# A change to a kernel

A Trainium2 kernel in raw Bass. Each change is traced through the code before it is run; then its result is given, and at the end why.

## The inputs

From the reference program:

~~~python
kernel_name = 'mk_rec_standalone_d1_rec_r8_f21417'
_drawn_inputs = setup_inputs
def setup_inputs(seed: int=0):
    np.random.seed(seed)
    _w = jnp.asarray
    def _rec_inputs():
        import jax
        import jax.numpy as jnp
        _rk = jax.random.key(seed)
        r_user_item_matrix = jax.random.uniform(jax.random.fold_in(_rk, 1), (2048, 750), jnp.float32, 0.0, 1)
        r_user_emb = -2.51807e-05 + 0.0199885 * jax.random.normal(jax.random.fold_in(_rk, 2), (2048, 64), jnp.float32)
        return (r_user_item_matrix, r_user_emb)
    r_user_item_matrix, r_user_emb = _rec_inputs()
    def _L0_rec_setup():
        import jax, jax.numpy as jnp
        import numpy as np
        U, I, F, H = (1000, 750, 128, 64)
        key = jax.random.key(seed)
        ks = jax.random.split(key, 7)
        return {'user_item_matrix': jax.random.uniform(ks[0], (U, I), dtype=jnp.float32), 'item_feature_matrix': jax.random.normal(ks[1], (I, F), dtype=jnp.float32), 'user_emb': jax.random.normal(ks[2], (U, H), dtype=jnp.float32) * 0.02, 'feat_w': jax.random.normal(ks[3], (F, H), dtype=jnp.float32) * (1.0 / np.sqrt(F)), 'feat_b': jax.random.normal(ks[4], (H,), dtype=jnp.float32) * 0.01, 'gcn_w': jax.random.normal(ks[5], (H, H), dtype=jnp.float32) * (1.0 / np.sqrt(H)), 'gcn_b': jax.random.normal(ks[6], (H,), dtype=jnp.float32) * 0.01}
    _L0_rec_all = _L0_rec_setup()
    _L0_rec_in = {k: v for k, v in _L0_rec_all.items() if k in ('item_feature_matrix', 'feat_w', 'feat_b', 'gcn_w', 'gcn_b')}
    del _L0_rec_all
    return {'r_user_item_matrix': r_user_item_matrix, 'r_user_emb': r_user_emb, 'L0_rec_item_feature_matrix': _L0_rec_in['item_feature_matrix'], 'L0_rec_feat_w': _L0_rec_in['feat_w'], 'L0_rec_feat_b': _L0_rec_in['feat_b'], 'L0_rec_gcn_w': _L0_rec_in['gcn_w'], 'L0_rec_gcn_b': _L0_rec_in['gcn_b']}
def setup_inputs(seed=0):
    import zlib
    import numpy as np
    out = dict(_drawn_inputs(seed))
    spreads = {}
    factors = {}
    for name, (base, spread) in spreads.items():
        noise = np.random.default_rng([zlib.crc32(name.encode()), seed]).standard_normal(out[name].shape)
        drawn = base * np.exp(spread * noise) if base else spread * noise
        out[name] = jnp.asarray(drawn.astype(out[name].dtype))
    for name, factor in factors.items():
        out[name] = (out[name] * factor).astype(out[name].dtype)
    return out
~~~

## The kernel

This version passes the check below.

~~~python
from contextlib import ExitStack
import concourse.bass as bass
from concourse import mybir
def lightgcn_scores(
    nc: bass.Bass,
    ratings: bass.AP,
    user_emb: bass.AP,
    user_emb_T: bass.AP,
    item_feat_T: bass.AP,
    small: bass.AP,
    scores: bass.AP,
):
    f32, f32r = mybir.dt.float32, mybir.dt.float32r
    ALU, ACT, AX = mybir.AluOpType, mybir.ActivationFunctionType, mybir.AxisListType
    P = 128
    USERS, ITEMS = ratings.shape
    H = user_emb.shape[1]
    TILES = USERS // P
    CHUNKS = 6
    IC = ITEMS // CHUNKS
    HALF = ITEMS // 2
    HPAD = HALF + 1
    UNITS = 4
    UW = USERS // UNITS // 2
    LOADS = [(0, 1), (1, 1)] + [(t, 2) for t in range(2, TILES, 2)]
    NL = len(LOADS)
    EG = 4
    E_AFTER = [1, 3, 4, 5]
    FLOOR = 1e-8
    R_dram = ratings.rearrange("(p t) i -> p t i", p=P)
    E_dram = user_emb.rearrange("(p t) h -> p t h", p=P)
    Y_dram = scores.rearrange("(p t) i -> p t i", p=P)
    def load_of(tile):
        return next(n for n, (t, k) in enumerate(LOADS) if t <= tile < t + k)
    def du_column(tile):
        return tile // 2 % 2 * (TILES // 2) + tile // 4 * 2 + tile % 2
    with ExitStack() as ctx:
        def sb(name, shape, dt=f32):
            return ctx.enter_context(nc.sbuf_tensor(name, shape, dt))
        def sem(name):
            return ctx.enter_context(nc.semaphore(name))
        R = sb("R", [P, TILES, ITEMS])
        RT = sb("RT", [IC, CHUNKS, USERS])
        Y = sb("Y", [P, TILES, ITEMS])
        S = sb("S", [P, small.shape[1]])
        E = sb("E", [P, TILES, H])
        ET = sb("ET", [P, UNITS, UW])
        FT = sb("FT", [P, ITEMS])
        WD = sb("WD", [P, P])
        ident, WW, fwT = S[:, 0:P], S[:, P:2 * P], S[0:H, 2 * P:3 * P]
        gb, fb = S[:, 3 * P:3 * P + 1], S[0:H, 3 * P + 1:3 * P + 2]
        FW = sb("FW", [P, 2 * H])
        X = sb("X", [IC, CHUNKS, H])
        half_neg = sb("half_neg", [P, TILES])
        rsum = sb("rsum", [P, TILES])
        rdeg = sb("rdeg", [P, TILES])
        du = sb("du", [P, TILES])
        duE = sb("duE", [P, TILES, H])
        csum = sb("csum", [IC, CHUNKS, NL])
        cdeg = sb("cdeg", [IC, CHUNKS])
        cdeg1 = sb("cdeg1", [IC, CHUNKS])
        di = sb("di", [IC, CHUNKS])
        diX = sb("diX", [IC, CHUNKS, 2, H])
        DU = sb("DU", [P, UNITS, UW])
        DI = sb("DI", [P, 2, HALF])
        duT = sb("duT", [TILES, P])
        duET = sb("duET", [P, UNITS, UW])
        AG = sb("AG", [P, 2, HALF])
        us = sb("us", [P, 2, UW])
        ub = sb("ub", [P, UW])
        vs = sb("vs", [P, 2, HALF])
        UO = sb("UO", [P, UNITS, 2, UW], f32r)
        Vh = sb("Vh", [P, 2, HPAD], f32r)
        Vl = sb("Vl", [P, 2, HPAD], f32r)
        PB = [ctx.enter_context(nc.psum_tensor(f"PB{i}", [P, 2, 512], f32)) for i in range(4)]
        s_load = [sem(f"s_load{n}") for n in range(NL)]
        s_small, s_feat, s_ET = (sem(f"s_{n}") for n in ("small", "feat", "ET"))
        s_E = [sem(f"s_E{a}") for a in range(TILES // EG)]
        s_wd0, s_wd, s_exp, s_pads = sem("s_wd0"), sem("s_wd"), sem("s_exp"), sem("s_pads")
        s_fw_mm, s_fw, s_x_mm, s_x = (sem(f"s_{n}") for n in ("fw_mm", "fw", "x_mm", "x"))
        s_rsum, s_rdeg, s_du, s_duE = (sem(f"s_{n}") for n in ("rsum", "rdeg", "du", "duE"))
        s_T, s_RT = sem("s_T"), sem("s_RT")
        s_cdeg, s_di, s_diX = sem("s_cdeg"), sem("s_di"), sem("s_diX")
        s_duT_mm, s_duT, s_du_out, s_DU0, s_duET = (sem(f"s_{n}") for n in ("duT_mm", "duT", "du_out", "DU0", "duET"))
        s_DU = sem("s_DU")
        s_DI_mm, s_DI = sem("s_DI_mm"), sem("s_DI")
        s_A, s_AG, s_V = sem("s_A"), [sem("s_AG0"), sem("s_AG1")], sem("s_V")
        s_B, s_us, s_ub = sem("s_B"), sem("s_us"), sem("s_ub")
        s_uhi, s_ulo = ([sem(f"s_{n}{h}") for h in range(2)] for n in ("uhi", "ulo"))
        s_vs, s_vhi, s_vlo = (sem(f"s_{n}") for n in ("vs", "vhi", "vlo"))
        s_C, s_Y, s_stored = sem("s_C"), {"A": sem("s_YA"), "V": sem("s_YV")}, sem("s_stored")
        du_dram = nc.dram_tensor("du_rows", (TILES, P), f32, kind="Internal").ap()
        block = ctx.enter_context(nc.Block())
        MOVERS = ["AA", "AV", "AV", "AV", "AA", "AV", "AV", "AV", "AV", "AV", "AV", "AA", "AV", "AV", "AV", "AV"]
        def moved(t, b):
            engine = MOVERS[t][b]
            return s_Y[engine], "".join(MOVERS)[:2 * t + b + 1].count(engine)
        SCORES = [3, 0, 2] * 4 + [1, 3, 0, 2]
        BEFORE = [[0, 0, 0, 0, 0, 0], [0, 0, 0, 0, 0, 0], [4, 4, 4, 4, 4, 4], [8, 8, 8, 11, 11, 11]]
        @block.sync
        def _(sp):
            sp.dma_start(S[:, :], small).then_inc(s_small, 16)
            for n, (t, k) in enumerate(LOADS):
                sp.dma_start(R[:, t:t + k, :], R_dram[:, t:t + k, :]).then_inc(s_load[n], 16)
                if n == 1:
                    sp.dma_start(FT[:, :], item_feat_T).then_inc(s_feat, 16)
                if n in E_AFTER:
                    a = E_AFTER.index(n)
                    sp.dma_start(E[:, EG * a:EG * a + EG, :], E_dram[:, EG * a:EG * a + EG, :]).then_inc(s_E[a], 16)
            sp.dma_start(ET[:, :, :], user_emb_T.rearrange("p (q n) -> p q n", q=UNITS)).then_inc(s_ET, 16)
            sp.wait_ge(s_duT, 1)
            sp.dma_start(du_dram, duT[:, :]).then_inc(s_du_out, 16)
            sp.wait_ge(s_du_out, 16)
            by_half = du_dram.rearrange("(h q j) p -> h q (j p)", q=UNITS, h=2)
            sp.dma_start(DU[:, 0:1, :],
                         by_half[:, 0:1].unsqueeze(1).to_broadcast([2, H, 1, UW])).then_inc(s_DU0, 16)
            sp.dma_start(DU[:, 1:UNITS, :],
                         by_half[:, 1:UNITS].unsqueeze(1).to_broadcast([2, H, UNITS - 1, UW])).then_inc(s_DU, 16)
            for t in range(TILES):
                for b in range(2):
                    sp.wait_ge(*moved(t, b))
                sp.dma_start(Y_dram[:, t, :], Y[:, t, :]).then_inc(s_stored, 16)
            sp.wait_ge(s_stored, 16 * TILES)
        def move_scores(engine, eng, copy, t):
            for b in range(2):
                if MOVERS[t][b] == engine:
                    eng.wait_ge(s_C, 2 * t + b + 1)
                    copy(Y[:, t, b * HALF:(b + 1) * HALF], PB[SCORES[t]][:, b, 0:HALF]).then_inc(s_Y[engine], 1)
        @block.scalar
        def _(act):
            for g, (t, k) in enumerate(LOADS):
                for c in range(CHUNKS):
                    act.wait_ge(s_T, CHUNKS * g + c + 1)
                    nc.scalar.activation(RT[:, c, t * P:(t + k) * P], PB[1 + c // 2][0:IC, c % 2, 0:k * P],
                                         ACT.Identity, accum_out=csum[:, c, g:g + 1]).then_inc(s_RT, 1)
            act.wait_ge(s_DI_mm, 1)
            nc.scalar.copy(DI[:, :, :], PB[3][:, :, 0:HALF]).then_inc(s_DI, 1)
            act.wait_ge(s_A, 1)
            nc.scalar.copy(AG[:, 1, :], PB[0][:, 1, 0:HALF]).then_inc(s_AG[1], 1)
            for b in range(2):
                act.wait_ge(s_vs, b + 1)
                nc.scalar.activation(Vh[:, b, 0:HALF], vs[:, b, :], ACT.Identity, bias=gb[:, :]).then_inc(s_vhi, 1)
            for t in range(TILES):
                move_scores("A", act, nc.scalar.copy, t)
        @block.gpsimd
        def _(pool):
            nc.gpsimd.memset(half_neg[:, :], -0.5).then_inc(s_exp, 1)
            nc.gpsimd.memset(WD[:, :], 0.0).then_inc(s_wd0, 1)
            pool.wait_ge(s_small, 16)
            pool.wait_ge(s_wd0, 1)
            for h in range(2):
                b = slice(H * h, H * h + H)
                nc.gpsimd.tensor_copy(WD[b, b], WW[b, b]).then_inc(s_wd, 1)
            pool.wait_ge(s_wd, 2)
            pool.wait_ge(s_exp, 1)
            for n, (t, k) in enumerate(LOADS):
                pool.wait_ge(s_rdeg, n + 1)
                if n >= 1:
                    pool.wait_ge(s_duE, n)
                d = du_column(t)
                nc.gpsimd.tensor_tensor(du[:, d:d + k], rdeg[:, t:t + k], half_neg[:, t:t + k],
                                        ALU.pow).then_inc(s_du, 1)
                pool.wait_ge(s_du, n + 1)
                if t % EG == 0:
                    pool.wait_ge(s_E[t // EG], 16)
                nc.gpsimd.tensor_tensor(duE[:, t:t + k, :], E[:, t:t + k, :],
                                        du[:, d:d + k].unsqueeze(2).to_broadcast([P, k, H]),
                                        ALU.mult).then_inc(s_duE, 1)
            pool.wait_ge(s_duE, NL)
            pool.wait_ge(s_cdeg, 2)
            nc.gpsimd.tensor_tensor(di[:, :], cdeg1[:, :], half_neg[0:IC, 0:CHUNKS], ALU.pow).then_inc(s_di, 1)
            pool.wait_ge(s_di, 1)
            pool.wait_ge(s_ET, 16)
            pool.wait_ge(s_DU0, 16)
            for q in range(UNITS):
                if q == 1:
                    pool.wait_ge(s_DU, 16)
                if q >= 1:
                    pool.wait_ge(s_duET, q)
                nc.gpsimd.tensor_tensor(duET[:, q, :], ET[:, q, :], DU[:, q, :], ALU.mult).then_inc(s_duET, 1)
            pool.wait_ge(s_duET, UNITS)
            for q in range(UNITS):
                pool.wait_ge(s_us, q + 1)
                if q >= 1:
                    pool.wait_ge(s_ulo[1], q)
                bias = gb[H:2 * H, :].to_broadcast([H, UW])
                nc.gpsimd.tensor_tensor(ub[H:2 * H, :], us[H:2 * H, q % 2, :], bias, ALU.add).then_inc(s_ub, 1)
                pool.wait_ge(s_ub, q + 1)
                nc.gpsimd.tensor_tensor(UO[H:2 * H, q, 1, :], us[H:2 * H, q % 2, :], bias,
                                        ALU.add).then_inc(s_uhi[1], 1)
                pool.wait_ge(s_uhi[1], q + 1)
                nc.gpsimd.tensor_tensor(UO[0:H, q, 1, :], ub[H:2 * H, :], UO[H:2 * H, q, 1, :].bitcast(f32),
                                        ALU.subtract).then_inc(s_ulo[1], 1)
        @block.vector
        def _(dve):
            nc.vector.memset(Vh[:, :, HALF:HPAD].bitcast(f32), 0.0).then_inc(s_pads, 1)
            nc.vector.memset(Vl[:, :, HALF:HPAD].bitcast(f32), 0.0).then_inc(s_pads, 1)
            def degrees(n):
                t, k = LOADS[n]
                dve.wait_ge(s_load[n], 16)
                nc.vector.reduce_sum(rsum[:, t:t + k], R[:, t:t + k, :], AX.X).then_inc(s_rsum, 1)
                dve.wait_ge(s_rsum, n + 1)
                nc.vector.tensor_scalar(rdeg[:, t:t + k], rsum[:, t:t + k], 1.0, FLOOR,
                                        ALU.add, ALU.max).then_inc(s_rdeg, 1)
            degrees(0)
            dve.wait_ge(s_fw_mm, 1)
            nc.vector.tensor_copy(FW[:, :], PB[0][:, 0, 0:2 * H]).then_inc(s_fw, 1)
            degrees(1)
            dve.wait_ge(s_fw, 1)
            dve.wait_ge(s_x_mm, 1)
            nc.vector.tensor_tensor(X[:, :, :], PB[0][0:IC, 1, 0:CHUNKS * H].rearrange("p (c h) -> p c h", c=CHUNKS),
                                    FW[0:IC, H:2 * H].unsqueeze(1).to_broadcast([IC, CHUNKS, H]),
                                    ALU.add).then_inc(s_x, 1)
            for n in range(2, NL):
                degrees(n)
            dve.wait_ge(s_duT_mm, 1)
            nc.vector.tensor_copy(duT[:, :], PB[1][0:TILES, 0, 0:P]).then_inc(s_duT, 1)
            dve.wait_ge(s_RT, NL * CHUNKS)
            nc.vector.reduce_sum(cdeg[:, :], csum[:, :, :], AX.X).then_inc(s_cdeg, 1)
            dve.wait_ge(s_cdeg, 1)
            nc.vector.tensor_scalar(cdeg1[:, :], cdeg[:, :], 1.0, FLOOR, ALU.add, ALU.max).then_inc(s_cdeg, 1)
            dve.wait_ge(s_di, 1)
            dve.wait_ge(s_x, 1)
            for a in range(2):
                nc.vector.tensor_tensor(diX[:, :, a, :], X[:, :, :],
                                        di[:, :].unsqueeze(2).to_broadcast([IC, CHUNKS, H]),
                                        ALU.mult).then_inc(s_diX, 1)
            dve.wait_ge(s_A, 1)
            nc.vector.tensor_copy(AG[:, 0, :], PB[0][:, 0, 0:HALF]).then_inc(s_AG[0], 1)
            def user_scaled(q):
                dve.wait_ge(s_B, q + 1)
                if q == 0:
                    dve.wait_ge(s_DU0, 16)
                if q == 1:
                    dve.wait_ge(s_DU, 16)
                if q >= 2:
                    dve.wait_ge(s_uhi[1], q - 1)
                nc.vector.tensor_tensor(us[:, q % 2, :], PB[1][:, q % 2, UW * (q // 2):UW * (q // 2) + UW],
                                        DU[:, q, :], ALU.mult).then_inc(s_us, 1)
            def user_parts(q):
                dve.wait_ge(s_us, q + 1)
                nc.vector.tensor_scalar(UO[0:H, q, 0, :], us[0:H, q % 2, :], gb[0:H, :], None,
                                        ALU.add).then_inc(s_uhi[0], 1)
                dve.wait_ge(s_uhi[0], q + 1)
                nc.vector.scalar_tensor_tensor(out=UO[H:2 * H, q, 0, :], in0=us[0:H, q % 2, :],
                                               scalar=gb[0:H, :], in1=UO[0:H, q, 0, :].bitcast(f32),
                                               op0=ALU.add, op1=ALU.subtract).then_inc(s_ulo[0], 1)
            def item_low(b):
                dve.wait_ge(s_vhi, b + 1)
                nc.vector.scalar_tensor_tensor(out=Vl[:, b, 0:HALF], in0=vs[:, b, :], scalar=gb[:, :],
                                               in1=Vh[:, b, 0:HALF].bitcast(f32),
                                               op0=ALU.add, op1=ALU.subtract).then_inc(s_vlo, 1)
            dve.wait_ge(s_small, 16)
            dve.wait_ge(s_DI, 1)
            for b in range(2):
                dve.wait_ge(s_V, b + 1)
                nc.vector.tensor_tensor(vs[:, b, :], PB[2][:, b, 0:HALF], DI[:, b, :], ALU.mult).then_inc(s_vs, 1)
            for b in range(2):
                item_low(b)
            for t in range(TILES):
                for q in range(UNITS):
                    if BEFORE[q][-1] == t:
                        user_scaled(q)
                        user_parts(q)
                move_scores("V", dve, nc.vector.tensor_copy, t)
        @block.tensor
        def _(pe):
            def transposes(g):
                t, k = LOADS[g]
                pe.wait_ge(s_load[g], 16)
                for c in range(CHUNKS):
                    if g >= 1:
                        pe.wait_ge(s_RT, CHUNKS * (g - 1) + c + 1)
                    for j in range(k):
                        last = nc.tensor.transpose(PB[1 + c // 2][0:IC, c % 2, j * P:(j + 1) * P],
                                                   R[:, t + j, c * IC:(c + 1) * IC], ident)
                    last.then_inc(s_T, 1)
            def aggregate(t):
                pe.wait_ge(s_duE, load_of(t + 1) + 1)
                for b in range(2):
                    if t == 0:
                        pe.wait_ge((s_fw, s_x)[b], 1)
                    for h in range(2):
                        last = nc.tensor.matmul(PB[0][H * h:H * h + H, b, 0:HALF], duE[:, t + h, :],
                                                R[:, t + h, b * HALF:(b + 1) * HALF],
                                                start=(t == 0), stop=(t == TILES - 2))
                if t == TILES - 2:
                    last.then_inc(s_A, 1)
            def propagate(q, chunks):
                out = PB[1][:, q % 2, UW * (q // 2):UW * (q // 2) + UW]
                if q >= 2 and chunks[0] == 0:
                    pe.wait_ge(s_us, q - 1)
                for c in chunks:
                    for h in range(2):
                        u0 = (2 * q + h) * UW
                        nc.tensor.matmul(out[H * h:H * h + H, :], diX[:, c, 0, :], RT[:, c, u0:u0 + UW],
                                         start=(c == 0), stop=False, skip_group_check=True)
                if chunks[-1] == CHUNKS - 1:
                    pe.wait_ge(s_duET, q + 1)
                    nc.tensor.matmul(out, WD[:, :], duET[:, q, :], start=False, stop=True,
                                     skip_group_check=True).then_inc(s_B, 1)
            def score(t):
                q, h, j = t // 4, t // 2 % 2, t % 2
                pe.wait_ge(s_ulo[h], q + 1)
                before = max((u for u in range(t) if SCORES[u] == SCORES[t]), default=None)
                if before is None:
                    if SCORES[t] == 1:
                        pe.wait_ge(s_us, UNITS)
                    elif SCORES[t] == 3:
                        pe.wait_ge(s_DI, 1)
                    elif SCORES[t] == 0:
                        for b in range(2):
                            pe.wait_ge(s_AG[b], 1)
                    else:
                        pe.wait_ge(s_vs, 2)
                for b in range(2):
                    if before is not None:
                        pe.wait_ge(*moved(before, b))
                    for V in (Vh, Vl):
                        if t == 0:
                            pe.wait_ge(s_vhi if V is Vh else s_vlo, b + 1)
                        last = nc.tensor.matmul(PB[SCORES[t]][:, b, 0:HPAD], UO[:, q, h, j * P:(j + 1) * P],
                                                V[:, b, :], start=(V is Vh), stop=(V is Vl))
                    last.then_inc(s_C, 1)
            pe.wait_ge(s_small, 16)
            nc.tensor.matmul(PB[0][:, 0, 0:H], fwT, WW[0:H, 0:H], start=True, stop=True)
            nc.tensor.matmul(PB[0][:, 0, H:2 * H], fb.to_broadcast([H, P]), WW[0:H, 0:H], start=True,
                             stop=True).then_inc(s_fw_mm, 1)
            transposes(0)
            transposes(1)
            pe.wait_ge(s_feat, 16)
            pe.wait_ge(s_fw, 1)
            for c in range(CHUNKS):
                last = nc.tensor.matmul(PB[0][0:IC, 1, c * H:(c + 1) * H], FT[:, c * IC:(c + 1) * IC], FW[:, 0:H],
                                        start=True, stop=True)
            last.then_inc(s_x_mm, 1)
            aggregate(0)
            transposes(2)
            transposes(3)
            aggregate(2)
            transposes(4)
            aggregate(4)
            transposes(5)
            transposes(6)
            aggregate(6)
            transposes(7)
            transposes(8)
            aggregate(8)
            pe.wait_ge(s_du, NL)
            pe.wait_ge(s_RT, CHUNKS * (NL - 1) + 1)
            nc.tensor.transpose(PB[1][0:TILES, 0, 0:P], du[:, :], ident).then_inc(s_duT_mm, 1)
            aggregate(10)
            aggregate(12)
            pe.wait_ge(s_RT, CHUNKS * NL)
            pe.wait_ge(s_di, 1)
            for c in range(CHUNKS):
                at = IC * (c % 3)
                last = nc.tensor.transpose(PB[3][:, c // 3, at:at + IC], di[:, c:c + 1].to_broadcast([IC, P]),
                                           ident[0:IC, 0:IC])
            last.then_inc(s_DI_mm, 1)
            aggregate(14)
            pe.wait_ge(s_diX, 2)
            for c in range(CHUNKS):
                at = IC * (c % 3)
                nc.tensor.matmul(PB[2][:, c // 3, at:at + IC], diX[:, c, :, :].rearrange("p a h -> p (a h)"),
                                 ident[0:IC, 0:IC], start=(c % 3 == 0), stop=False, is_transpose=True,
                                 skip_group_check=True)
            pe.wait_ge(s_duT, 1)
            pe.wait_ge(s_wd, 2)
            for b in range(2):
                pe.wait_ge(s_AG[b], 1)
                nc.tensor.matmul(PB[2][:, b, 0:HALF], WW[:, :], AG[:, b, :], start=False, stop=True,
                                 skip_group_check=True).then_inc(s_V, 1)
            pe.wait_ge(s_pads, 2)
            for t in range(TILES):
                for q in range(UNITS):
                    chunks = [c for c in range(CHUNKS) if BEFORE[q][c] == t]
                    if chunks:
                        propagate(q, chunks)
                score(t)
def kernel(r_user_item_matrix, r_user_emb, L0_rec_item_feature_matrix, L0_rec_feat_w, L0_rec_feat_b,
           L0_rec_gcn_w, L0_rec_gcn_b):
    import numpy as np
    import concourse.bacc as bacc
    from concourse.bass_utils import run_bass_kernel_spmd
    ratings, emb, feats, feat_w, feat_b, gcn_w, gcn_b = (
        np.asarray(a) for a in (r_user_item_matrix, r_user_emb, L0_rec_item_feature_matrix, L0_rec_feat_w,
                                L0_rec_feat_b, L0_rec_gcn_w, L0_rec_gcn_b))
    users, items = ratings.shape
    hidden = emb.shape[1]
    emb_T = emb.reshape(128, 4, 2, 2, hidden).transpose(2, 4, 1, 3, 0).reshape(2 * hidden, users // 2)
    small = np.zeros((128, 3 * 128 + 2), dtype=ratings.dtype)
    small[:, 0:128] = np.eye(128)
    small[:, 128:256] = np.tile(gcn_w, (2, 2))
    small[0:hidden, 256:384] = feat_w.T
    small[:, 384] = np.tile(gcn_b, 2)
    small[0:hidden, 385] = feat_b
    arrays = {"ratings": ratings, "user_emb": emb, "user_emb_T": emb_T, "item_feat_T": feats.T, "small": small}
    arrays = {name: np.ascontiguousarray(a) for name, a in arrays.items()}
    nc = bacc.Bacc("TRN2", target_bir_lowering=False, num_devices=1)
    args = [nc.dram_tensor(name, a.shape, mybir.dt.from_np(a.dtype), kind="ExternalInput").ap()
            for name, a in arrays.items()]
    out = nc.dram_tensor("scores", (users, items), mybir.dt.float32, kind="ExternalOutput").ap()
    lightgcn_scores(nc, *args, out)
    result = run_bass_kernel_spmd(nc, [arrays], core_ids=[0])
    return result.results[0]["scores"]
~~~

## The check

Each version is built for the chip and then run in the instruction-level simulator with its race detector on. The run must end, and the outputs must be finite and agree with the reference within bounds. A version can fail by a data race, a semaphore race, a deadlock, NaN or inf, wrong values, a read of memory that it has not written, or a refusal by the build. The simulator fills memory that was never written with NaN and refuses most reads of bytes that still belong to an earlier tile.

## Change 1, to the kernel above

~~~diff
--- before.py
+++ after.py
@@ -25,6 +25,8 @@
     LOADS = [(0, 1), (1, 1)] + [(t, 2) for t in range(2, TILES, 2)]
     NL = len(LOADS)
     EG = 4
+    FEATURES_AFTER = 4
+    X_AT = 6
     E_AFTER = [1, 3, 4, 5]
     FLOOR = 1e-8
     R_dram = ratings.rearrange("(p t) i -> p t i", p=P)
@@ -91,18 +93,19 @@
         s_C, s_Y, s_stored = sem("s_C"), {"A": sem("s_YA"), "V": sem("s_YV")}, sem("s_stored")
         du_dram = nc.dram_tensor("du_rows", (TILES, P), f32, kind="Internal").ap()
         block = ctx.enter_context(nc.Block())
-        MOVERS = ["AA", "AV", "AV", "AV", "AA", "AV", "AV", "AV", "AV", "AV", "AV", "AA", "AV", "AV", "AV", "AV"]
+        MOVERS = ['AV', 'VA', 'AA', 'AA', 'AV', 'VV', 'AA', 'AV', 'AV', 'AV', 'AA', 'AA', 'AV', 'VV', 'AV', 'AV']
         def moved(t, b):
             engine = MOVERS[t][b]
             return s_Y[engine], "".join(MOVERS)[:2 * t + b + 1].count(engine)
+        PIECES = [1, 1, 1, 2]
         SCORES = [3, 0, 2] * 4 + [1, 3, 0, 2]
-        BEFORE = [[0, 0, 0, 0, 0, 0], [0, 0, 0, 0, 0, 0], [4, 4, 4, 4, 4, 4], [8, 8, 8, 11, 11, 11]]
+        BEFORE = [[0, 0, 0, 0, 0, 0], [0, 0, 0, 0, 0, 0], [3, 3, 3, 3, 3, 3], [11, 11, 11, 11, 11, 11]]
         @block.sync
         def _(sp):
             sp.dma_start(S[:, :], small).then_inc(s_small, 16)
             for n, (t, k) in enumerate(LOADS):
                 sp.dma_start(R[:, t:t + k, :], R_dram[:, t:t + k, :]).then_inc(s_load[n], 16)
-                if n == 1:
+                if n == FEATURES_AFTER:
                     sp.dma_start(FT[:, :], item_feat_T).then_inc(s_feat, 16)
                 if n in E_AFTER:
                     a = E_AFTER.index(n)
@@ -202,23 +205,27 @@
                 dve.wait_ge(s_rsum, n + 1)
                 nc.vector.tensor_scalar(rdeg[:, t:t + k], rsum[:, t:t + k], 1.0, FLOOR,
                                         ALU.add, ALU.max).then_inc(s_rdeg, 1)
+            def features():
+                dve.wait_ge(s_fw, 1)
+                dve.wait_ge(s_x_mm, 1)
+                nc.vector.tensor_tensor(X[:, :, :], PB[3][0:IC, 1, 0:CHUNKS * H].rearrange("p (c h) -> p c h", c=CHUNKS),
+                                        FW[0:IC, H:2 * H].unsqueeze(1).to_broadcast([IC, CHUNKS, H]),
+                                        ALU.add).then_inc(s_x, 1)
             degrees(0)
             dve.wait_ge(s_fw_mm, 1)
             nc.vector.tensor_copy(FW[:, :], PB[0][:, 0, 0:2 * H]).then_inc(s_fw, 1)
-            degrees(1)
-            dve.wait_ge(s_fw, 1)
-            dve.wait_ge(s_x_mm, 1)
-            nc.vector.tensor_tensor(X[:, :, :], PB[0][0:IC, 1, 0:CHUNKS * H].rearrange("p (c h) -> p c h", c=CHUNKS),
-                                    FW[0:IC, H:2 * H].unsqueeze(1).to_broadcast([IC, CHUNKS, H]),
-                                    ALU.add).then_inc(s_x, 1)
-            for n in range(2, NL):
+            for n in range(1, NL):
                 degrees(n)
+                if n == X_AT:
+                    features()
             dve.wait_ge(s_duT_mm, 1)
             nc.vector.tensor_copy(duT[:, :], PB[1][0:TILES, 0, 0:P]).then_inc(s_duT, 1)
             dve.wait_ge(s_RT, NL * CHUNKS)
             nc.vector.reduce_sum(cdeg[:, :], csum[:, :, :], AX.X).then_inc(s_cdeg, 1)
             dve.wait_ge(s_cdeg, 1)
             nc.vector.tensor_scalar(cdeg1[:, :], cdeg[:, :], 1.0, FLOOR, ALU.add, ALU.max).then_inc(s_cdeg, 1)
+            if X_AT >= NL:
+                features()
             dve.wait_ge(s_di, 1)
             dve.wait_ge(s_x, 1)
             for a in range(2):
@@ -239,12 +246,15 @@
                                         DU[:, q, :], ALU.mult).then_inc(s_us, 1)
             def user_parts(q):
                 dve.wait_ge(s_us, q + 1)
-                nc.vector.tensor_scalar(UO[0:H, q, 0, :], us[0:H, q % 2, :], gb[0:H, :], None,
-                                        ALU.add).then_inc(s_uhi[0], 1)
-                dve.wait_ge(s_uhi[0], q + 1)
-                nc.vector.scalar_tensor_tensor(out=UO[H:2 * H, q, 0, :], in0=us[0:H, q % 2, :],
-                                               scalar=gb[0:H, :], in1=UO[0:H, q, 0, :].bitcast(f32),
-                                               op0=ALU.add, op1=ALU.subtract).then_inc(s_ulo[0], 1)
+                w = UW // PIECES[q]
+                for n in range(PIECES[q]):
+                    cols = slice(n * w, n * w + w)
+                    nc.vector.tensor_scalar(UO[0:H, q, 0, cols], us[0:H, q % 2, cols], gb[0:H, :], None,
+                                            ALU.add).then_inc(s_uhi[0], 1)
+                    dve.wait_ge(s_uhi[0], sum(PIECES[:q]) + n + 1)
+                    nc.vector.scalar_tensor_tensor(out=UO[H:2 * H, q, 0, cols], in0=us[0:H, q % 2, cols],
+                                                   scalar=gb[0:H, :], in1=UO[0:H, q, 0, cols].bitcast(f32),
+                                                   op0=ALU.add, op1=ALU.subtract).then_inc(s_ulo[0], 1)
             def item_low(b):
                 dve.wait_ge(s_vhi, b + 1)
                 nc.vector.scalar_tensor_tensor(out=Vl[:, b, 0:HALF], in0=vs[:, b, :], scalar=gb[:, :],
@@ -271,15 +281,17 @@
                 for c in range(CHUNKS):
                     if g >= 1:
                         pe.wait_ge(s_RT, CHUNKS * (g - 1) + c + 1)
+                    if g == X_AT and c == CHUNKS - 1:
+                        pe.wait_ge(s_x, 1)
                     for j in range(k):
                         last = nc.tensor.transpose(PB[1 + c // 2][0:IC, c % 2, j * P:(j + 1) * P],
                                                    R[:, t + j, c * IC:(c + 1) * IC], ident)
                     last.then_inc(s_T, 1)
             def aggregate(t):
                 pe.wait_ge(s_duE, load_of(t + 1) + 1)
+                if t == 0:
+                    pe.wait_ge(s_fw, 1)
                 for b in range(2):
-                    if t == 0:
-                        pe.wait_ge((s_fw, s_x)[b], 1)
                     for h in range(2):
                         last = nc.tensor.matmul(PB[0][H * h:H * h + H, b, 0:HALF], duE[:, t + h, :],
                                                 R[:, t + h, b * HALF:(b + 1) * HALF],
@@ -301,7 +313,10 @@
                                      skip_group_check=True).then_inc(s_B, 1)
             def score(t):
                 q, h, j = t // 4, t // 2 % 2, t % 2
-                pe.wait_ge(s_ulo[h], q + 1)
+                if h == 0:
+                    pe.wait_ge(s_ulo[0], sum(PIECES[:q]) + j * PIECES[q] // 2 + 1)
+                else:
+                    pe.wait_ge(s_ulo[1], q + 1)
                 before = max((u for u in range(t) if SCORES[u] == SCORES[t]), default=None)
                 if before is None:
                     if SCORES[t] == 1:
@@ -322,18 +337,20 @@
                         last = nc.tensor.matmul(PB[SCORES[t]][:, b, 0:HPAD], UO[:, q, h, j * P:(j + 1) * P],
                                                 V[:, b, :], start=(V is Vh), stop=(V is Vl))
                     last.then_inc(s_C, 1)
+            def features():
+                pe.wait_ge(s_feat, 16)
+                pe.wait_ge(s_fw, 1)
+                pe.wait_ge(s_RT, CHUNKS * X_AT)
+                for c in range(CHUNKS):
+                    last = nc.tensor.matmul(PB[3][0:IC, 1, c * H:(c + 1) * H], FT[:, c * IC:(c + 1) * IC], FW[:, 0:H],
+                                            start=True, stop=True)
+                last.then_inc(s_x_mm, 1)
             pe.wait_ge(s_small, 16)
             nc.tensor.matmul(PB[0][:, 0, 0:H], fwT, WW[0:H, 0:H], start=True, stop=True)
             nc.tensor.matmul(PB[0][:, 0, H:2 * H], fb.to_broadcast([H, P]), WW[0:H, 0:H], start=True,
                              stop=True).then_inc(s_fw_mm, 1)
             transposes(0)
             transposes(1)
-            pe.wait_ge(s_feat, 16)
-            pe.wait_ge(s_fw, 1)
-            for c in range(CHUNKS):
-                last = nc.tensor.matmul(PB[0][0:IC, 1, c * H:(c + 1) * H], FT[:, c * IC:(c + 1) * IC], FW[:, 0:H],
-                                        start=True, stop=True)
-            last.then_inc(s_x_mm, 1)
             aggregate(0)
             transposes(2)
             transposes(3)
@@ -341,11 +358,12 @@
             transposes(4)
             aggregate(4)
             transposes(5)
+            features()
+            aggregate(6)
             transposes(6)
-            aggregate(6)
             transposes(7)
+            aggregate(8)
             transposes(8)
-            aggregate(8)
             pe.wait_ge(s_du, NL)
             pe.wait_ge(s_RT, CHUNKS * (NL - 1) + 1)
             nc.tensor.transpose(PB[1][0:TILES, 0, 0:P], du[:, :], ident).then_inc(s_duT_mm, 1)
~~~

### Trace

1. The hunks, in order.
 - Constants: `FEATURES_AFTER = 4` and `X_AT = 6`.
 - `MOVERS` is rewritten, `PIECES = [1, 1, 1, 2]` is new, and `BEFORE` puts q=2 at t=3 and q=3 at t=11.
 - Sync: the FT load goes after load 4.
 - Vector: `features()` holds the X add, now from PB[3] bank 1, placed after `degrees(6)`. `user_parts` is cut into pieces on `s_uhi[0]` and `s_ulo[0]`.
 - Tensor: a `s_x` wait in `transposes(6)`, the `s_x` wait dropped from `aggregate(0)`, and new `s_ulo[0]` counts in `score`. `features()` writes PB[3] bank 1 after `transposes(5)`, and aggregates 6 and 8 run one transpose group earlier.

2. Numbers: LOADS are (0,1), (1,1), (2,2) ... (14,2), so NL=9. CHUNKS=6, IC=125, HALF=375, UW=256. Group g raises `s_T` and `s_RT` to 6g+6.

3. Can the feature matmuls write PB[3] bank 1 while ScalarE still reads it? Chunk c=5 of each group lands in `PB[3]`, bank 1. `pe.wait_ge(s_RT, CHUNKS * X_AT)` waits for 36, which is the c=5 evacuation of group 5. Groups 0 to 5 precede it on the queue, and ACT is strict FIFO. ScalarE returns to that bank only at `s_T` 42. The width is 6*64=384 fp32, within one bank of 512. Closed.

4. Can a later write overtake the VectorE read of X? In `transposes(6)`, c=4 writes PB[3] bank 0, a different bank. For c=5, `g == X_AT and c == CHUNKS - 1` waits for `s_x` 1 before bank 1 is written. The read covers partitions 0:125, columns 0:384, all written by the six matmuls and gated by `s_x_mm`. Each has `start=True`; clearing bits leaves earlier columns' data, as the Trainium skill's PSUM page states, and none accumulates. Both banks are kept apart.

5. Does dropping `s_x` from `aggregate(0)` expose PB[0] bank 1? The X matmuls no longer go there, so `start=(t == 0)` is that bank's first write. Bank 0 was read by the FW copy, and `pe.wait_ge(s_fw, 1)` now precedes both banks. h=0 and h=1 cover partitions 0:64 and 64:128, so their zero regions are disjoint quadrants. Nothing is lost with the removed wait.

6. Operands of the features: FW is guarded by `s_fw` on both engines, and FT by `s_feat` 16, its only DMA, issued after load 4 without any wait in front. X is read for diX after `s_x` 1. `if X_AT >= NL` is false, so X is added once.

7. Does the new order form a cycle? VectorE passes degrees 0 to 6 on loads alone (plus `s_fw_mm`), then waits for `s_x_mm`. TensorE before features needs `s_duE` of 2, 3 and 4 (aggregates 0, 2, 4), which need `s_rdeg` up to 4; those are given. `s_RT` 36 needs only ScalarE. Then `aggregate(6)` needs `s_duE` 5 and `aggregate(8)` needs 6, from degrees 4 and 5, already past. The `s_x` wait comes after `s_x_mm` on the PE queue. GpSimd needs E quarters at t=0,4,8,12; each is loaded by the SP queue without a wait. No cycle.

8. Moved aggregates: R tiles 6,7 are load 4 and tiles 8,9 load 5. `transposes(4)` and `transposes(5)` have already waited for those loads. The duT transpose still waits for `s_du` 9 and `s_RT` 49, the c=0 evacuation of group 8 in PB[1] bank 0. Fine.

9. Pieces: q=0,1,2 raise `s_uhi[0]` to 1,2,3. q=3 has w=128 and waits for 3+0+1=4, then 5, each just incremented by the same piece. `s_ulo[0]` goes 1,2,3,4,5. Does `score` ask for the right value? q=0, j=1: `1*1//2`=0, so 1. q=2: 3 for both j. q=3, j=0: 4; j=1: 3+1+1=5. The columns read, `j * P:(j + 1) * P`, are exactly piece j, high and low rows. GpSimd uses only the index 1 semaphores, so no other waiter holds an old count. Operand starts stay at partitions 0 and 64, and both SBUF inputs start at 0.

10. BEFORE, q=2 at t=3: output is PB[1] bank 0, columns 256:512, after `s_us` 1, so the q=0 read of that bank is over before `start` clears it. q=1 lives in bank 1. q=3 at t=11 waits for `s_us` 2 and uses bank 1. The us slots: `user_scaled(2)` waits for `s_uhi[1]` 1 and `user_scaled(3)` for 2, after GpSimd's last read of the slot; the VectorE readers of the slot are covered by VectorE's own waits in between: `user_parts(1)` waits for `s_us` 2 and `user_parts(2)` for 3, each raised by a VectorE instruction issued after the slot's last VectorE read. Ordered.

11. Who needs q=2? `score(8)` needs `s_ulo[0]` 3, given by VectorE at t=3. `score(12)` takes PB[1], waits for `s_us` 4 and `s_ulo[0]` 4; VectorE gives both at t=11, after V moves for t≤10 whose scores precede. `propagate(3)` is before `score(11)`, so `s_B` 4 does not depend on it. No wait in either direction closes a loop.

12. MOVERS: 16 two-letter entries. `moved` counts in t,b order, the order each engine issues. `score(3)`, PB[3], waits for A1 and V1. `score(4)`, PB[0], waits for V2 and A2 from 'VA'. `score(8)`, PB[2], waits for V4 and V5 from tile 5. `score(13)` waits on tile 9's A and V. Could VectorE's tile 3 work block `score(3)`? V1 was issued at t=0, so no. `score(5)` needs A3, A4, whose `s_C` 5, 6 come from `score(2)`. Each bank has one mover, and its wait precedes reuse. The stores wait for both halves.

13. Weighing: the riskiest access is the reuse of PB[3] bank 1 for the features, closed by the `s_RT` 36 wait before and the `s_x` wait at c=5 after. The split of q=3 is matched by its counts 4 and 5. No fault was found on any schedule, so the forecast is that the version passes.

Verdict before the run: it passes the check (chance of passing: 94 in 100).

### Result

The version passed the check.

## Why change 1 passed

A near version failed with a data race:

~~~text
PsumBankConflict: PSUM bank conflict (core 0): PE WRITE(PB3) and the earlier DVE READ(PB3) both use PSUM bank 7, partitions 0-31, and nothing orders them: the earlier instruction is DVE instruction #25 and engine PE is only synchronized with DVE instructions through #24.
Prior Instruction I-428 : DVE TensorTensor wait:S[s_x_mm]>=1 out=[dt.float32@X_set:[[384, 125], [1, 384]]] in=[dt.float32@PB3_set+512:[[1024, 125], [1, 384]], dt.float32@FW_set+64:[[128, 125], [0, 6], [1, 64]]] op=AluOpType.add  update:S[s_x]++1
[cut]
~~~

From that version to this one (the hunks that bear on the fault; 3 others are left out):

~~~diff
--- before.py
+++ after.py
@@ -26,6 +26,6 @@
     NL = len(LOADS)
     EG = 4
-    FEATURES_AFTER = 8
-    X_AT = 9
+    FEATURES_AFTER = 4
+    X_AT = 6
     E_AFTER = [1, 3, 4, 5]
     FLOOR = 1e-8
@@ -352,4 +359,5 @@
             aggregate(4)
             transposes(5)
+            features()
             aggregate(6)
             transposes(6)
@@ -357,5 +365,4 @@
             aggregate(8)
             transposes(8)
-            features()
             pe.wait_ge(s_du, NL)
             pe.wait_ge(s_RT, CHUNKS * (NL - 1) + 1)
~~~

The most fragile place is PB[3] bank 1. TensorE now puts the feature matmuls there, VectorE reads them once for X, and TensorE then reuses the bank.

Here `X_AT = 6`. In `transposes(6)` the line `if g == X_AT and c == CHUNKS - 1: pe.wait_ge(s_x, 1)` stands before the c=5 write to that bank. The DI transposes, which also write PB[3] bank 1 for c = 3 to 5, come later on the same queue and are covered by it. Before the feature matmuls, `pe.wait_ge(s_RT, CHUNKS * X_AT)` waits for 36, the c=5 evacuation of group 5.

The near version had `X_AT = 9` and `features()` after `transposes(8)`. Groups end at 8, so the `s_x` wait was never issued. The message names the VectorE add that updates `s_x` as the unordered read of PB3; the PE write is likely a DI transpose with c of 3 or more. Those wait for `s_RT` 54 and `s_di` 1. `s_di` follows `s_cdeg` 2, which VectorE raises just before that add, which fits "only synchronized with DVE instructions through #24".

The rule is in the message and on the PSUM page: two engines on one bank and quadrant must be ordered.

On a chip. No chip run of this version is shown, and a pass in the simulator leaves that open.

The trace in hindsight. The forecast was right, and step 4 decided it: it found the `s_x` wait before the c=5 write of group 6. Step 3 closed the other side with 36. The recounts agree: `s_ulo[0]` 4 and 5 for the q=3 pieces, `s_RT` 49 for the duT transpose, V4 and V5 for `score(8)`. Step 4 did not name the DI transposes, the likely writer in the near version's race, but its wait precedes them on the queue. The pass settles, for the simulator, the wait cycles of steps 7 and 11 and the split counts of step 9. No step rested on left-out lines.

To carry over. When a wait is issued only if a loop index equals a placement constant, check that the loop reaches that constant. If it does not, find what else orders the bank's next writer, here the DI transposes, after the reader.
